# A change to a kernel

A Trainium2 kernel in Tile. Each change is traced through the code before it is run; then its result is given, and at the end why.

## The inputs

From the reference program:

~~~python
kernel_name = 'mk_conv_preact_d2_conv_nhwc768_6fa7ff'
def setup_inputs(seed: int = 0):
    np.random.seed(seed)
    _w = jnp.asarray
    def _rec_inputs():
        import jax
        import jax.numpy as jnp
        _gk = jax.random.key(seed)
        x = -0.0005963 + 1.001 * jax.random.normal(jax.random.fold_in(_gk, 1), (4, 32, 32, 768), jnp.float32)
        return x
    x = _rec_inputs()
    def _L0_conv_setup():
        import jax, jax.numpy as jnp
        import numpy as np
        NUM_HEADS = 12
        def _get_rel_pos(size: int, rel_pos: jnp.ndarray) -> jnp.ndarray:
            coords = jnp.arange(size)[:, None] - jnp.arange(size)[None, :] + (size - 1)
            return rel_pos[coords]
        key = jax.random.key(seed)
        ks = jax.random.split(key, 6)
        C = 768
        hd = C // NUM_HEADS
        H = W = 32
        x = jax.random.normal(ks[0], (4, H, W, C), dtype=jnp.float32)
        Wqkv = jax.random.normal(ks[1], (C, 3 * C), dtype=jnp.float32) * 0.02
        Wproj = jax.random.normal(ks[2], (C, C), dtype=jnp.float32) * 0.02
        bproj = jax.random.normal(ks[3], (C,), dtype=jnp.float32) * 0.02
        rel_pos_h = jax.random.normal(ks[4], (2 * H - 1, hd), dtype=jnp.float32) * 0.02
        rel_pos_w = jax.random.normal(ks[5], (2 * W - 1, hd), dtype=jnp.float32) * 0.02
        return {'x': x, 'Wqkv': Wqkv, 'Wproj': Wproj, 'bproj': bproj, 'rel_pos_h': rel_pos_h, 'rel_pos_w': rel_pos_w}
    _L0_conv_all = _L0_conv_setup()
    _L0_conv_in = {k: v for k, v in _L0_conv_all.items() if k in ('Wqkv', 'Wproj', 'bproj', 'rel_pos_h', 'rel_pos_w', )}
    del _L0_conv_all
    def _L1_conv_setup():
        import jax, jax.numpy as jnp
        import numpy as np
        NUM_HEADS = 12
        def _rel_index(size):
            return jnp.arange(size)[:, None] - jnp.arange(size)[None, :] + (size - 1)
        key = jax.random.key(seed)
        ks = jax.random.split(key, 7)
        B, H, W, C = (192, 14, 14, 768)
        d = C // NUM_HEADS
        L = 2 * 14 - 1
        return {'x': jax.random.normal(ks[0], (B, H, W, C), dtype=jnp.float32), 'qkv_w': jax.random.normal(ks[1], (3 * C, C), dtype=jnp.float32) * 0.02, 'qkv_b': jax.random.normal(ks[2], (3 * C,), dtype=jnp.float32) * 0.02, 'proj_w': jax.random.normal(ks[3], (C, C), dtype=jnp.float32) * 0.02, 'proj_b': jax.random.normal(ks[4], (C,), dtype=jnp.float32) * 0.02, 'rel_pos_h': jax.random.normal(ks[5], (L, d), dtype=jnp.float32) * 0.02, 'rel_pos_w': jax.random.normal(ks[6], (L, d), dtype=jnp.float32) * 0.02}
    _L1_conv_all = _L1_conv_setup()
    _L1_conv_in = {k: v for k, v in _L1_conv_all.items() if k in ('qkv_w', 'qkv_b', 'proj_w', 'proj_b', 'rel_pos_h', 'rel_pos_w', )}
    del _L1_conv_all
    return {
        "x": x,
        "L0_conv_Wqkv": _L0_conv_in["Wqkv"],
        "L0_conv_Wproj": _L0_conv_in["Wproj"],
        "L0_conv_bproj": _L0_conv_in["bproj"],
        "L0_conv_rel_pos_h": _L0_conv_in["rel_pos_h"],
        "L0_conv_rel_pos_w": _L0_conv_in["rel_pos_w"],
        "L1_conv_qkv_w": _L1_conv_in["qkv_w"],
        "L1_conv_qkv_b": _L1_conv_in["qkv_b"],
        "L1_conv_proj_w": _L1_conv_in["proj_w"],
        "L1_conv_proj_b": _L1_conv_in["proj_b"],
        "L1_conv_rel_pos_h": _L1_conv_in["rel_pos_h"],
        "L1_conv_rel_pos_w": _L1_conv_in["rel_pos_w"],
    }
~~~

## The kernel

This version passes the check below.

~~~python
from contextlib import ExitStack
import concourse.bass as bass
import concourse.tile as tile
from concourse import mybir
from concourse._compat import with_exitstack
from concourse.masks import make_identity
FP = mybir.dt.float32
AF = mybir.ActivationFunctionType
ALU = mybir.AluOpType
P = 128
B, HW, C = 4, 32, 768
S = HW * HW
NH, D = 12, 64
NC = C // P
NT = S // P
NG, GS = 32, C // 32
EPS = 1e-5
SCALE = D ** -0.5
HALF = 512
LAYERS = 2
NP = NH // 2
FULL = 2 * HW - 1
BIG = 3.0e38
@with_exitstack
def attention_blocks(ctx: ExitStack, tc: tile.TileContext, a: dict, out: bass.AP):
    nc = tc.nc
    PSUM = bass.MemoryType.PSUM
    const = ctx.enter_context(tc.tile_pool(name="const", bufs=1))
    wpool = ctx.enter_context(tc.tile_pool(name="weights", bufs=4))
    wopool = ctx.enter_context(tc.tile_pool(name="wo", bufs=2))
    xpool = ctx.enter_context(tc.tile_pool(name="x", bufs=7))
    apool = ctx.enter_context(tc.tile_pool(name="attn", bufs=7))
    qkpool = ctx.enter_context(tc.tile_pool(name="qk", bufs=2))
    vpool = ctx.enter_context(tc.tile_pool(name="v", bufs=2))
    scpool = ctx.enter_context(tc.tile_pool(name="sc", bufs=6))
    tbpool = ctx.enter_context(tc.tile_pool(name="tb", bufs=4))
    ptpool = ctx.enter_context(tc.tile_pool(name="pt", bufs=1))
    relpool = ctx.enter_context(tc.tile_pool(name="rel", bufs=2))
    iopool = ctx.enter_context(tc.tile_pool(name="io", bufs=2))
    small = ctx.enter_context(tc.tile_pool(name="small", bufs=4))
    dram = ctx.enter_context(tc.tile_pool(name="scratch", bufs=1, space=bass.MemoryType.DRAM))
    dram2 = ctx.enter_context(tc.tile_pool(name="scratch2", bufs=2, space=bass.MemoryType.DRAM))
    ps_s = ctx.enter_context(tc.tile_pool(name="ps_s", bufs=3, space=PSUM))
    ps_m = ctx.enter_context(tc.tile_pool(name="ps_m", bufs=2, space=PSUM))
    mid = [dram.tile([C, S], FP, tag=f"mid{b}", name=f"mid{b}") for b in range(B)]
    srcs = [[a["x"][b] for b in range(B)], mid]
    dsts = [mid, [out[b] for b in range(B)]]
    images = [(l, b) for l in range(LAYERS) for b in range(B)]
    NI = len(images)
    NPAIR = NI * NP
    xn_of, w_of, wo_of = {}, {}, {}
    def load_x(im):
        l, b = images[im]
        xn_of[im] = [xpool.tile([P, S], FP, tag="xn", name=f"xn_{im}_{c}") for c in range(NC)]
        for c in range(NC):
            nc.sync.dma_start(out=xn_of[im][c], in_=srcs[l][b][c * P : (c + 1) * P, :])
    def load_w(g):
        im, pair = divmod(g, NP)
        src = a[f"wqkv{images[im][0]}"][pair].rearrange("k p (c o) -> k p c o", c=NC)
        for which in range(3):
            w = wpool.tile([P, NC, P], FP, tag="w", name=f"w_{g}_{which}")
            w_of[g, which] = w
            nc.sync.dma_start(out=w, in_=src[which])
    load_x(0)
    load_w(0)
    ident = const.tile([P, P], FP, tag="ident", name="ident")
    make_identity(nc, ident)
    grp = const.tile([P, NC, NG], FP, tag="grp", name="grp")
    nc.gpsimd.memset(grp, 1.0 / GS)
    grpT = const.tile([NG, C], FP, tag="grpT", name="grpT")
    nc.gpsimd.memset(grpT, 1.0)
    for sign, base in ((1, 0), (-1, GS - 1)):
        nc.gpsimd.affine_select(
            out=grp, in_=grp, compare_op=ALU.is_ge, fill=0.0, base=base,
            pattern=[[sign * P, NC], [-sign * GS, NG]], channel_multiplier=sign,
        )
        nc.gpsimd.affine_select(
            out=grpT, in_=grpT, compare_op=ALU.is_ge, fill=0.0, base=base,
            pattern=[[sign, C]], channel_multiplier=-sign * GS,
        )
    tabs = []
    for l in range(LAYERS):
        tab = const.tile([P, 2, 2 * HW], FP, tag=f"tab{l}", name=f"tab{l}")
        nc.gpsimd.memset(tab, 0.0)
        for i, ax in enumerate("hw"):
            src = a[f"rel{ax}{l}"]
            n = src.shape[1]
            nc.sync.dma_start(out=tab[:, i, FULL - n : FULL], in_=src)
            if n < FULL:
                nc.gpsimd.tensor_copy(
                    tab[:, i, : FULL - n],
                    tab[:, i, FULL - n : FULL - n + 1].to_broadcast([P, FULL - n]),
                )
        nc.gpsimd.tensor_scalar(tab, tab, 1.0 / SCALE, None, ALU.mult)
        tabs.append(tab.rearrange("p a r -> p (a r)"))
    bo = []
    for l in range(LAYERS):
        t = const.tile([P, NC], FP, tag=f"bo{l}", name=f"bo{l}")
        nc.sync.dma_start(out=t, in_=a[f"bo{l}"])
        bo.append(t)
    bqkv = const.tile([P, 3, NP], FP, tag="bqkv", name="bqkv")
    nc.sync.dma_start(out=bqkv, in_=a["bqkv1"].rearrange("p (k n) -> p k n", k=3))
    nc.gpsimd.tensor_scalar(bqkv[:, 0, :], bqkv[:, 0, :], SCALE * SCALE, None, ALU.mult)
    mv_of = {}
    def norm_stats(im):
        xn = xn_of[im]
        mv = small.tile([P, NC, 2], FP, tag="mv", name=f"mv_{im}")
        mv_of[im] = mv
        for c in range(NC):
            st = small.tile([P, 2, 6], FP, tag="st", name=f"st_{im}_{c}")
            for i in range(2):
                nc.vector.bn_stats(st[:, i, :], xn[c][:, i * HALF : (i + 1) * HALF])
            nc.vector.bn_aggr(mv[:, c, :], st.rearrange("p i s -> p (i s)"))
    def group_mean(cols, name):
        t = ps_m.tile([P, HALF], FP, tag="m", name=f"gm_{name}")
        for c in range(NC):
            nc.tensor.matmul(
                t[0:NG, 0:1], lhsT=grp[:, c, :], rhs=cols(c), start=(c == 0), stop=(c == NC - 1)
            )
        return t[0:NG, 0:1]
    def to_channels(g, name):
        t = ps_m.tile([P, HALF], FP, tag="m", name=f"gb_{name}")
        for c in range(NC):
            nc.tensor.matmul(
                t[:, c : c + 1], lhsT=grpT[:, c * P : (c + 1) * P], rhs=g, start=True, stop=True
            )
        return t[:, 0:NC]
    def norm_apply(im):
        xn, mv, n = xn_of[im], mv_of[im], f"{im}"
        g = small.tile([NG, 4], FP, tag="g", name=f"g_{n}")
        mean = small.tile([P, NC], FP, tag="mean", name=f"mean_{n}")
        rstd = small.tile([P, NC], FP, tag="rstd", name=f"rstd_{n}")
        var = small.tile([P, NC], FP, tag="var", name=f"var_{n}")
        nc.vector.tensor_copy(g[:, 0:1], group_mean(lambda c: mv[:, c, 0:1], f"mean_{n}"))
        nc.vector.tensor_copy(mean, to_channels(g[:, 0:1], f"mean_{n}"))
        nc.vector.tensor_tensor(var, mv[:, :, 0], mean, ALU.subtract)
        nc.vector.tensor_tensor(var, var, var, ALU.mult)
        nc.vector.tensor_tensor(var, var, mv[:, :, 1], ALU.add)
        nc.vector.tensor_scalar(
            g[:, 1:2], group_mean(lambda c: var[:, c : c + 1], f"var_{n}"), EPS, None, ALU.add
        )
        nc.scalar.activation(g[:, 2:3], g[:, 1:2], AF.Sqrt)
        nc.vector.reciprocal(g[:, 3:4], g[:, 2:3])
        nc.vector.tensor_copy(rstd, to_channels(g[:, 3:4], f"rstd_{n}"))
        for c in range(NC):
            nc.vector.tensor_scalar(
                xn[c], xn[c], mean[:, c : c + 1], rstd[:, c : c + 1],
                ALU.subtract, ALU.mult,
            )
    qkv_of, v_of, rel_of, t_of = {}, {}, {}, {}
    def project_in(g, which, i):
        im, pair = divmod(g, NP)
        l = images[im][0]
        xn, w = xn_of[im], w_of[g, which]
        cols = slice(i * HALF, (i + 1) * HALF)
        if i == 0:
            pool, tag = (scpool, "sc") if which == 2 else (qkpool, "qk"[which])
            qkv_of[g, which] = pool.tile([P, S], FP, tag=tag, name=f"{'qkv'[which]}_{g}")
        to = qkv_of[g, which]
        t = ps_m.tile([P, HALF], FP, tag="m", name=f"pj_{g}_{which}_{i}")
        for c in range(NC):
            nc.tensor.matmul(
                t, lhsT=w[:, c, :], rhs=xn[c][:, cols],
                start=(c == 0), stop=(c == NC - 1),
            )
            if c < NC - 1:
                yield True
        bias = bqkv[:, which, pair : pair + 1]
        if which == 0:
            if l == 0:
                nc.scalar.activation(to[:, cols], t, AF.Copy, scale=SCALE)
            else:
                nc.scalar.activation(to[:, cols], t, AF.Identity, bias=bias, scale=SCALE * SCALE)
        elif l == 0:
            nc.vector.tensor_copy(to[:, cols], t)
        else:
            nc.vector.tensor_scalar(to[:, cols], t, bias, None, ALU.add)
        if which == 0:
            early.append(lambda: positions(g, i))
        if which == 2:
            late.append(lambda: turn_values(g, i))
        yield True
    def turn_values(g, i):
        if i == 0:
            v_of[g] = vpool.tile([P, NT, P], FP, tag="v", name=f"v_{g}")
        t = ps_m.tile([P, 4, P], FP, tag="m", name=f"vt_{g}_{i}")
        for j in range(4):
            at = 4 * i + j
            nc.tensor.transpose(t[:, j, :], qkv_of[g, 2][:, at * P : (at + 1) * P], ident)
        nc.scalar.copy(v_of[g][:, 4 * i : 4 * i + 4, :], t)
    def positions(g, i):
        l = images[g // NP][0]
        q = qkv_of[g, 0]
        if i == 0:
            t_of[g] = dram2.tile([2, S, P], FP, tag="tdr", name=f"tdr_{g}")
            rel_of[g] = relpool.tile([P, 2, 2, NT, HW], FP, tag="rel", name=f"rel_{g}")
        ps = ps_s.tile([P, 2, 4, P], FP, tag="s", name=f"tp_{g}_{i}")
        for j in range(4):
            for h in range(2):
                rows = slice(h * D, (h + 1) * D)
                at = 4 * i + j
                nc.tensor.matmul(
                    ps[:, h, j, :], lhsT=q[rows, at * P : (at + 1) * P], rhs=tabs[l][rows, :],
                    start=True, stop=True,
                )
        t = scpool.tile([P, 2, 4, P], FP, tag="sc", name=f"t_{g}_{i}")
        nc.scalar.copy(t, ps)
        td = t_of[g]
        for h in range(2):
            nc.sync.dma_start(
                out=td[h, i * HALF : (i + 1) * HALF, :].rearrange("(j p) r -> p j r", p=P),
                in_=t[:, h, :, :],
            )
        if i == 1:
            for h in range(2):
                for ax in range(2):
                    for y in range(4):
                        row = 32 * y * P + HW - 1 + 2 * HW * ax - (y if ax == 0 else 0)
                        src = bass.AP(
                            td.tensor, td[h].offset + row,
                            [[P - ax, HW], [4 * HW * P - (4 if ax == 0 else 0), NT], [1, HW]],
                        )
                        nc.sync.dma_start(out=rel_of[g][32 * y : 32 * y + 32, h, ax, :, :], in_=src)
    sc_of, tb_of, pt_of, attn_of = {}, {}, {}, {}
    def biases(g, n):
        rel = rel_of[g]
        for h in range(2):
            sc = scpool.tile([P, HW, HW], FP, tag="sc", name=f"sc_{g}_{n}_{h}")
            sc_of[g, n, h] = sc
            nc.gpsimd.tensor_tensor(
                sc, rel[:, h, 0, n, :].unsqueeze(2).to_broadcast([P, HW, HW]),
                rel[:, h, 1, n, :].unsqueeze(1).to_broadcast([P, HW, HW]), ALU.add,
            )
    def scores(g, n):
        q, k = qkv_of[g, 0], qkv_of[g, 1]
        ps = [ps_s.tile([P, S], FP, tag="s", name=f"s_{g}_{n}_{h}") for h in range(2)]
        for i in range(2):
            cols = slice(i * HALF, (i + 1) * HALF)
            for h in range(2):
                rows = slice(h * D, (h + 1) * D)
                nc.tensor.matmul(
                    ps[h][:, cols], lhsT=q[rows, n * P : (n + 1) * P], rhs=k[rows, cols],
                    start=True, stop=True,
                )
        st = small.tile([P, 3, 2], FP, tag="sm", name=f"sm_{g}_{n}")
        for h in range(2):
            sc = sc_of[g, n, h].rearrange("p y x -> p (y x)")
            nc.vector.tensor_tensor_reduce(
                out=sc, in0=ps[h], in1=sc, scale=-1.0, scalar=BIG, op0=ALU.add, op1=ALU.min,
                accum_out=st[:, 0, h : h + 1],
            )
            nc.scalar.activation(
                sc, sc, AF.Exp, bias=st[:, 0, h : h + 1], scale=-1.0,
                accum_out=st[:, 1, h : h + 1],
            )
        nc.vector.reciprocal(st[:, 2, :], st[:, 1, :])
        for h in range(2):
            sc = sc_of[g, n, h].rearrange("p y x -> p (y x)")
            nc.gpsimd.tensor_scalar(sc, sc, st[:, 2, h : h + 1], 1.0, ALU.mult, ALU.mult)
    def turn(g, n):
        half, quarter, j = n // 4, n // 2 % 2, n % 2
        for h in range(2):
            if n % 4 == 0:
                pt_of[g, half, h] = ptpool.tile(
                    [P, NT, 2, 4, 2 * HW], FP, tag=f"pt{h}", name=f"pt_{g}_{half}_{h}"
                )
            if j == 0:
                tb_of[h] = tbpool.tile([P, HW, 2, HW], FP, tag="tb", name=f"tb_{g}_{n}_{h}")
            tb, pt = tb_of[h], pt_of[g, half, h]
            nc.vector.transpose(tb[:, :, j, :], sc_of[g, n, h])
            if j == 1:
                for y in range(4):
                    for r in range(4):
                        nc.sync.dma_start(
                            out=pt[32 * y : 32 * y + 32, :, quarter, r, :],
                            in_=tb[32 * r : 32 * r + 32, y::4, :, :].rearrange("p k n i -> p k (n i)"),
                        )
    def weigh(g, half):
        if half == 0:
            attn_of[g] = apool.tile([P, S], FP, tag="attn", name=f"attn_{g}")
        av = ps_m.tile([P, HALF], FP, tag="m", name=f"av_{g}_{half}")
        for k in range(NT):
            for h in range(2):
                rows = slice(h * D, (h + 1) * D)
                nc.tensor.matmul(
                    av[rows, :], lhsT=v_of[g][:, k, rows],
                    rhs=pt_of[g, half, h][:, k].rearrange("p q r t -> p (q r t)"),
                    start=(k == 0), stop=(k == NT - 1),
                )
        for q in range(2):
            at = half * HALF + q * 2 * P
            nc.vector.tensor_copy(
                attn_of[g][:, at : at + 2 * P].rearrange("p (n r i) -> p r n i", n=2, r=4),
                av[:, q * 2 * P : (q + 1) * 2 * P].rearrange("p (r n i) -> p r n i", n=2, r=4),
            )
    def project_out(im, o, i):
        l, b = images[im]
        rows = slice(o * P, (o + 1) * P)
        cols = slice(i * HALF, (i + 1) * HALF)
        if i == 0:
            wo_of[im, o] = wopool.tile([P, NC, P], FP, tag="wo", name=f"wo_{im}_{o}")
            nc.sync.dma_start(
                out=wo_of[im, o], in_=a[f"wo{l}"][o].rearrange("p (c o) -> p c o", c=NC)
            )
        w = wo_of[im, o]
        res = iopool.tile([P, HALF], FP, tag="res", name=f"res_{im}_{o}_{i}")
        nc.sync.dma_start(out=res, in_=srcs[l][b][rows, cols])
        t = ps_m.tile([P, HALF], FP, tag="m", name=f"o_{im}_{o}_{i}")
        for c in range(NC):
            nc.tensor.matmul(
                t, lhsT=w[:, c, :], rhs=attn_of[im * NP + c][:, cols],
                start=(c == 0), stop=(c == NC - 1),
            )
            if c < NC - 1:
                yield True
        nc.vector.scalar_tensor_tensor(res, t, bo[l][:, o : o + 1], res, ALU.add, ALU.add)
        nc.sync.dma_start(out=dsts[l][b][rows, cols], in_=res)
        yield True
    early, late = [], []
    def run(todo):
        while todo:
            todo.pop(0)()
    def prepare(g):
        return [project_in(g, which, i) for which in range(3) for i in range(2)]
    def put_out(im):
        return [project_out(im, o, i) for o in range(NC) for i in range(2)]
    def take(groups, n):
        while groups and n:
            if next(groups[0], None) is None:
                groups.pop(0)
            else:
                n -= 1
    with tc.manual_schedule(engines={mybir.EngineType.PE}):
        norm_stats(0)
        norm_apply(0)
        todo = prepare(0)
        while todo:
            take(todo, 1)
            run(early)
        run(late)
        load_w(1)
        biases(0, 0)
        scores(0, 0)
        biases(0, 1)
        units = [(g, n) for g in range(NPAIR) for n in range(NT)]
        outs, todo = [], []
        for at, (g, n) in enumerate(units):
            im, pair = divmod(g, NP)
            last = pair == NP - 1
            if n == 0 and g + 1 < NPAIR:
                todo = prepare(g + 1)
            if outs and n == 2:
                todo = todo[:-4] + [x for i in range(4) for x in [outs[i], todo[i - 4]]] + outs[4:6]
                outs = outs[6:]
            if outs and n == 0 and pair == 1:
                todo = [x for i in range(3) for x in [outs[2 * i], outs[2 * i + 1], todo[i]]] + todo[3:]
                outs = []
            if n == 6 and pair == NP - 2 and im + 1 < NI:
                load_x(im + 1)
                norm_stats(im + 1)
            if n == 0 and last and im + 1 < NI:
                norm_apply(im + 1)
            if n == 2 and g + 2 < NPAIR:
                load_w(g + 2)
            run(early)
            if at + 1 < len(units):
                scores(*units[at + 1])
            if at + 2 < len(units):
                biases(*units[at + 2])
            ready = list(late)
            late.clear()
            turn(g, n)
            if not last or n > 1:
                take(todo, -(-6 * len(todo) // (NT - n)))
            if n % 4 == 1 and at > 4:
                weigh(*(units[at - 2][0], n // 4 ^ 1))
                if n == 1 and pair == 0:
                    outs = put_out(im - 1)
            run(ready)
            if n == NT - 1:
                take(todo, 6 * len(todo))
                run(early)
                run(late)
        weigh(NPAIR - 1, 1)
        outs = put_out(NI - 1)
        take(outs, 6 * len(outs))
def kernel(
    x, L0_conv_Wqkv, L0_conv_Wproj, L0_conv_bproj, L0_conv_rel_pos_h, L0_conv_rel_pos_w,
    L1_conv_qkv_w, L1_conv_qkv_b, L1_conv_proj_w, L1_conv_proj_b, L1_conv_rel_pos_h,
    L1_conv_rel_pos_w,
):
    import concourse.bacc as bacc
    import numpy as np
    from concourse.bass_utils import run_bass_kernel_spmd
    def by_pair(w):
        return w.reshape(NC, P, 3, NP, P).transpose(3, 2, 1, 0, 4).reshape(NP, 3, P, NC * P)
    def by_output(w):
        return w.reshape(NC, P, NC, P).transpose(2, 1, 0, 3).reshape(NC, P, NC * P)
    def table(r):
        r = np.asarray(r)[::-1].T
        return np.concatenate([r, r], axis=0)
    arrays = {
        "x": np.asarray(x).reshape(B, S, C).transpose(0, 2, 1),
        "wqkv0": by_pair(np.asarray(L0_conv_Wqkv)),
        "wqkv1": by_pair(np.asarray(L1_conv_qkv_w).T),
        "wo0": by_output(np.asarray(L0_conv_Wproj)),
        "wo1": by_output(np.asarray(L1_conv_proj_w).T),
        "bqkv1": np.asarray(L1_conv_qkv_b).reshape(3 * NP, P).T,
        "bo0": np.asarray(L0_conv_bproj).reshape(NC, P).T,
        "bo1": np.asarray(L1_conv_proj_b).reshape(NC, P).T,
        "relh0": table(L0_conv_rel_pos_h),
        "relw0": table(L0_conv_rel_pos_w),
        "relh1": table(L1_conv_rel_pos_h),
        "relw1": table(L1_conv_rel_pos_w),
    }
    arrays = {n: np.ascontiguousarray(v) for n, v in arrays.items()}
    nc = bacc.Bacc("TRN2", target_bir_lowering=False, num_devices=1)
    aps = {n: nc.dram_tensor(f"in_{n}", v.shape, FP, kind="ExternalInput").ap() for n, v in arrays.items()}
    out = nc.dram_tensor("out", (B, C, S), FP, kind="ExternalOutput").ap()
    with tile.TileContext(nc) as tc:
        attention_blocks(tc, aps, out)
    r = run_bass_kernel_spmd(nc, [{f"in_{n}": v for n, v in arrays.items()}], core_ids=[0])
    got = r.results[0]["out"]
    return np.ascontiguousarray(got.transpose(0, 2, 1)).reshape(B, HW, HW, C)
~~~

## The check

Each version is built for the chip and then run in the instruction-level simulator with its race detector on. The run must end, and the outputs must be finite and agree with the reference within bounds. A version can fail by a data race, a semaphore race, a deadlock, NaN or inf, wrong values, a read of memory that it has not written, or a refusal by the build. The simulator fills memory that was never written with NaN and refuses most reads of bytes that still belong to an earlier tile. Tile gives a tile its slot at its first write; tiles of one tag take their slots in the order in which the code first writes them, while other ready work may be reordered; a deadlock over slots is found when the kernel is built.

## Change 1, to the kernel above

~~~diff
--- before.py
+++ after.py
@@ -156,7 +156,9 @@
         if i == 0:
             pool, tag = (scpool, "sc") if which == 2 else (qkpool, "qk"[which])
             qkv_of[g, which] = pool.tile([P, S], FP, tag=tag, name=f"{'qkv'[which]}_{g}")
-        to = qkv_of[g, which]
+        to = qkv_of[g, which][:, cols]
+        if which == 2:
+            to = qkv_of[g, 2].rearrange("p (k j y) -> p y k j", y=4, k=NT)[:, 2 * i : 2 * i + 2]
         t = ps_m.tile([P, HALF], FP, tag="m", name=f"pj_{g}_{which}_{i}")
         for c in range(NC):
             nc.tensor.matmul(
@@ -165,20 +167,22 @@
             )
             if c < NC - 1:
                 yield True
+        if which == 2:
+            t = t.rearrange("p (y k j) -> p y k j", y=2, k=NT)
         bias = bqkv[:, which, pair : pair + 1]
         if which == 0:
             if l == 0:
-                nc.scalar.activation(to[:, cols], t, AF.Copy, scale=SCALE)
+                nc.scalar.activation(to, t, AF.Copy, scale=SCALE)
             else:
-                nc.scalar.activation(to[:, cols], t, AF.Identity, bias=bias, scale=SCALE * SCALE)
+                nc.scalar.activation(to, t, AF.Identity, bias=bias, scale=SCALE * SCALE)
         elif l == 0:
-            nc.vector.tensor_copy(to[:, cols], t)
+            nc.vector.tensor_copy(to, t)
         else:
-            nc.vector.tensor_scalar(to[:, cols], t, bias, None, ALU.add)
+            nc.vector.tensor_scalar(to, t, bias, None, ALU.add)
         if which == 0:
             early.append(lambda: positions(g, i))
-        if which == 2:
-            late.append(lambda: turn_values(g, i))
+        if which == 2 and i == 1:
+            late.extend([lambda: turn_values(g, 0), lambda: turn_values(g, 1)])
         yield True
     def turn_values(g, i):
         if i == 0:
@@ -192,33 +196,31 @@
         l = images[g // NP][0]
         q = qkv_of[g, 0]
         if i == 0:
-            t_of[g] = dram2.tile([2, S, P], FP, tag="tdr", name=f"tdr_{g}")
+            t_of[g] = dram2.tile([S, 2 * P], FP, tag="tdr", name=f"tdr_{g}")
             rel_of[g] = relpool.tile([P, 2, 2, NT, HW], FP, tag="rel", name=f"rel_{g}")
-        ps = ps_s.tile([P, 2, 4, P], FP, tag="s", name=f"tp_{g}_{i}")
+        ps = ps_s.tile([P, 4, 2, P], FP, tag="s", name=f"tp_{g}_{i}")
         for j in range(4):
             for h in range(2):
                 rows = slice(h * D, (h + 1) * D)
                 at = 4 * i + j
                 nc.tensor.matmul(
-                    ps[:, h, j, :], lhsT=q[rows, at * P : (at + 1) * P], rhs=tabs[l][rows, :],
+                    ps[:, j, h, :], lhsT=q[rows, at * P : (at + 1) * P], rhs=tabs[l][rows, :],
                     start=True, stop=True,
                 )
-        t = scpool.tile([P, 2, 4, P], FP, tag="sc", name=f"t_{g}_{i}")
-        nc.scalar.copy(t, ps)
+        t = scpool.tile([P, 4, 2 * P], FP, tag="sc", name=f"t_{g}_{i}")
+        nc.scalar.copy(t, ps.rearrange("p j h r -> p j (h r)"))
         td = t_of[g]
-        for h in range(2):
-            nc.sync.dma_start(
-                out=td[h, i * HALF : (i + 1) * HALF, :].rearrange("(j p) r -> p j r", p=P),
-                in_=t[:, h, :, :],
-            )
+        nc.scalar.dma_start(
+            out=td[i * HALF : (i + 1) * HALF, :].rearrange("(j p) r -> p j r", p=P), in_=t
+        )
         if i == 1:
             for h in range(2):
                 for ax in range(2):
                     for y in range(4):
-                        row = 32 * y * P + HW - 1 + 2 * HW * ax - (y if ax == 0 else 0)
+                        at = HW * y * 2 * P + h * P + HW - 1 + 2 * HW * ax - (y if ax == 0 else 0)
                         src = bass.AP(
-                            td.tensor, td[h].offset + row,
-                            [[P - ax, HW], [4 * HW * P - (4 if ax == 0 else 0), NT], [1, HW]],
+                            td.tensor, td.offset + at,
+                            [[2 * P - ax, HW], [P * 2 * P - (4 if ax == 0 else 0), NT], [1, HW]],
                         )
                         nc.sync.dma_start(out=rel_of[g][32 * y : 32 * y + 32, h, ax, :, :], in_=src)
     sc_of, tb_of, pt_of, attn_of = {}, {}, {}, {}
@@ -269,12 +271,11 @@
             tb, pt = tb_of[h], pt_of[g, half, h]
             nc.vector.transpose(tb[:, :, j, :], sc_of[g, n, h])
             if j == 1:
-                for y in range(4):
-                    for r in range(4):
-                        nc.sync.dma_start(
-                            out=pt[32 * y : 32 * y + 32, :, quarter, r, :],
-                            in_=tb[32 * r : 32 * r + 32, y::4, :, :].rearrange("p k n i -> p k (n i)"),
-                        )
+                for r in range(4):
+                    nc.sync.dma_start(
+                        out=pt[:, :, quarter, r, :].rearrange("(j y) k t -> j y k t", y=4),
+                        in_=tb[32 * r : 32 * r + 32].rearrange("j (y k) n i -> j y k (n i)", y=4),
+                    )
     def weigh(g, half):
         if half == 0:
             attn_of[g] = apool.tile([P, S], FP, tag="attn", name=f"attn_{g}")
@@ -367,8 +368,8 @@
                 scores(*units[at + 1])
             if at + 2 < len(units):
                 biases(*units[at + 2])
-            ready = list(late)
-            late.clear()
+            ready = late[:1]
+            del late[:1]
             turn(g, n)
             if not last or n > 1:
                 take(todo, -(-6 * len(todo) // (NT - n)))
@@ -380,7 +381,6 @@
             if n == NT - 1:
                 take(todo, 6 * len(todo))
                 run(early)
-                run(late)
         weigh(NPAIR - 1, 1)
         outs = put_out(NI - 1)
         take(outs, 6 * len(outs))
~~~

### Trace

1. The hunks, in order.
 - `project_in`: `to` becomes a view. For `which == 2` it is a permuted view of the "sc" staging tile, and `t` is viewed to match.
 - The `late` list: both `turn_values` calls are queued only after `i == 1`.
 - `positions`: DRAM tile `tdr` becomes `[S, 2 * P]`. PSUM tile `tp` (tag "s") becomes `[P, 4, 2, P]`, with `t` to match. One store on the scalar queue replaces two on sync, and the gather offsets are new.
 - `turn`: 4 DMAs replace 16, and `pt` partitions are viewed as `(j y)`.
 - Main loop: `ready = late[:1]`, and `run(late)` at `n == NT - 1` is removed.

2. Value permutation: do `v` and `pt` still agree on the key order?
 - `nc.vector.transpose` gives tb[32r+x, Y, n, i] = sc[32r+i, Y, x], for key 32Y + x.
 - The new DMA asks for pt partition 4j+y, index k, from tb[32r+j, Y = 8y+k], which is key 256y + 32k + j.
 - The staging write puts t column 256y' + 32k + j of half i into column 128k + 4j + (2i+y'). Its key is 512i + 256y' + 32k + j = 256(2i+y') + 32k + j.
 - `turn_values` transposes columns 128k..128k+127, so v[4j+y, k] holds key 256y + 32k + j.
 - First (y=0, k=0, j=0): key 0 on both sides. Middle (y=2, k=3, j=5): 613. Last (y=3, k=7, j=31): 1023. The intended maps agree.

3. Are the new copies legal? Both sides are [128, 2, 8, 32] with the partition in dim 0, and `t` is the only PSUM input. The output is fp32 in SBUF with free steps 1, 128 and 4. VectorE may do this. Half 0 writes y = 0, 1 and half 1 writes y = 2, 3, so all 1024 columns exist before either `turn_values` reads them.

4. Does `late` still deliver `v` in time?
 - Group 0: `run(late)` before the units empties both calls.
 - Ordinary group: the yields reach 5, 11, 16, 21, 26, 30, 36. The second value half therefore ends at n=6, and the calls run at n=7 and at the next n=0.
 - Pair 1 with `outs`: the half ends at n=7, so the calls run at the next n=0 and n=1.
 - The last pair of an image starts at n=2 and also ends at n=7.
 - The first reader is `weigh(g, 0)` at n=5. The `weigh` at n=1 reads the previous group's `v`, and bufs=2 holds both. This closes.

5. Could the longer-held staging tile deadlock the six "sc" slots?
 - At n=0 the live tiles are the staging tile, two of the current unit and two of the next, which makes five. The first bias tile takes the sixth slot.
 - The second bias tile needs the current unit's `turn` for h=0, which waits for none of these bias tiles.
 - The next `positions` tile comes from `run(early)` at n=2, after the staging tile's last reader at n=1. No cycle appears.

6. `tdr` addressing.
 - The row pitch is now 256, with h at offset 128.
 - For h=1, ax=1, y=3 the start is 24576 + 128 + 31 + 64 = 24799. The last element adds 31·255 + 7·32768 + 31, giving 262111, below 262144.
 - For ax=0, y=3, n=7 the column starts at 31 - 3 - 28 = 0.
 - Each query row gives its own 32 entries, as before. The move of the store to the scalar queue is covered by Tile's tracking of `td`.

7. PSUM in `positions`: which banks do the two heads write?
 - Before, `ps[:, h, j, :]` in `[P, 2, 4, P]` put h at byte 2048h. Head 0 filled the first bank and head 1 the second.
 - Now `ps[:, j, h, :]` has byte offset 1024j + 512h. j=0 h=0 is 0–511, j=0 h=1 is 512–1023, j=1 covers 1024–2047, and j=2 opens the second bank. Both heads now write each bank.
 - The operands are `q[rows, ...]` and `tabs[l][rows, :]`, with rows 0–63 for h=0 and 64–127 for h=1. The contraction uses 64 rows starting at 0 or 64, so the two heads are different row tiles of the array.
 - Each output has 128 partitions and 128 fp32 columns, so both heads touch all four quadrants of the bank.

8. Does anything order those two writes?
 - They are adjacent on the tensor queue: (j=0, h=0), (j=0, h=1), (j=1, h=0), and so on, with no wait on each other's completion.
 - The Trainium skill's page on TensorE says that matmuls in distinct row groups run concurrently, starting about 4 ns apart, although they finish in program order.
 - Its page "PSUM — Partial Sum Buffer" says that different row tiles may not access the same bank at once. Writes of four or more fp32 columns raise the collision error, and software must synchronise them. Disjoint columns do not help, because the unit is bank × quadrant.
 - Does Tile insert the wait? Its same-bank serialization covers pairs of two engines. Two TensorE instructions get queue order only, which is stated to be insufficient across row tiles.
 - `scores` alternates heads too, but its `ps[h]` are separate tiles. `weigh` splits column tiles with the full 128-row contraction. Only `positions` has the conflict.
 - It is reached on the first `positions(0, 0)`, within `prepare(0)`, on every schedule.

9. The `turn` DMA.
 - The destination view `"(j y) k t -> j y k t"` has dim 0 stepping four partitions and dim 1 stepping one partition.
 - The skill's page "DMA: Bandwidth & Descriptors" states that a non-leading SBUF dim that steps whole partitions builds but mis-addresses, since the partition comes from dim 0 only. Taken literally, partitions 4j+1..4j+3 of `pt` would not receive their data and `weigh` would read unwritten bytes.
 - Whether the builder folds j and y into one partition dim is not printed. This is a second danger, met later than step 8.

10. Weighing. The permutation, the `late` timing, the slots and the gather offsets hold up. The merged `tp` layout places two row tiles in one PSUM bank with nothing between them, from the first projection on. The `turn` destination is a possible later fault (wrong or unwritten data). The forecast is that the check stops on the PSUM bank conflict between the two heads' matmuls in `positions`.

Verdict before the run: it fails with a data race (chance of passing: 14 in 100).

### Result

The version failed with a data race.

~~~text
PsumBankConflict: PSUM bank conflict (core 0): PE WRITE(tp_0_0_243) and the earlier PE WRITE(tp_0_0_243) both use PSUM bank 0, partitions 0-31, and nothing orders them: the earlier instruction is PE instruction #31 and engine PE is only synchronized with PE instructions through #30. PSUM collision: two Tensor Engine matmuls from different row tiles (stationary operands at SBUF partitions 0 and 64, tiling mode 64x128) write the same PSUM bank quadrant (partitions 0-127 and 0-127) without ordering. The PE array runs different row tiles of one tiling mode concurrently; on trn2 this is NRT error 1004 (PSUM_COLLISION) at 4 or more fp32 columns per matmul and silently wrong sums at 1-2 columns.
Prior Instruction I-244 :  PE Matmult wait:S[Pool_49]>=11 out=[dt.float32@tp_0_0_243_set:[[1024, 128], [1, 128]]] in=[dt.float32@tab0_139_set:[[128, 64], [1, 128]], dt.float32@q_0_232_set:[[1024, 64], [1, 128]]] start_tensor_calc=True stop_tensor_calc=True tile_size=(64, 128) tile_position=(0, 0) 
Current Instruction I-245 :  PE Matmult out=[dt.float32@tp_0_0_243_set+128:[[1024, 128], [1, 128]]] in=[dt.float32@tab0_139_set+8192:[[128, 64], [1, 128]], dt.float32@q_0_232_set+65536:[[1024, 64], [1, 128]]] start_tensor_calc=True stop_tensor_calc=True tile_size=(64, 128) tile_position=(64, 0) 
~~~

## Trying a fix

Steps 7 and 8 found this fault: the message's `tp_0_0_243` is their `tp` tile. I-244 is j=0, h=0 at tile position (0, 0); I-245 is h=1 at (64, 0), output offset +128, in the same bank 0. Ordering reaches only #30, not #31.

~~~diff
--- before.py
+++ after.py
@@ -199,5 +199,5 @@
             t_of[g] = dram2.tile([S, 2 * P], FP, tag="tdr", name=f"tdr_{g}")
             rel_of[g] = relpool.tile([P, 2, 2, NT, HW], FP, tag="rel", name=f"rel_{g}")
-        ps = ps_s.tile([P, 4, 2, P], FP, tag="s", name=f"tp_{g}_{i}")
+        ps = ps_s.tile([P, 2, 4, P], FP, tag="s", name=f"tp_{g}_{i}")
         for j in range(4):
             for h in range(2):
@@ -205,9 +205,9 @@
                 at = 4 * i + j
                 nc.tensor.matmul(
-                    ps[:, j, h, :], lhsT=q[rows, at * P : (at + 1) * P], rhs=tabs[l][rows, :],
+                    ps[:, h, j, :], lhsT=q[rows, at * P : (at + 1) * P], rhs=tabs[l][rows, :],
                     start=True, stop=True,
                 )
         t = scpool.tile([P, 4, 2 * P], FP, tag="sc", name=f"t_{g}_{i}")
-        nc.scalar.copy(t, ps.rearrange("p j h r -> p j (h r)"))
+        nc.scalar.copy(t.rearrange("p j (h r) -> p h j r", h=2), ps)
         td = t_of[g]
         nc.scalar.dma_start(
~~~

Each head again fills its own 2048-byte bank, so the two row tiles never share one. The copy swaps h and j while writing SBUF, with free steps 128, 256 and 1, and the single merged store and its offsets stay. No slot or byte is added. The remaining risk is the `turn` destination of step 9, which this fault hid: its j and y steps, 4 and 1 partitions, could fold into one dimension of 128, which makes a pass more likely than not. Chance of passing: 70 in 100.

The patched version stopped with an error in the simulator.

~~~text
ValueError: pt_0_0_0_384: access pattern [[16384, 32], [512, 32], [1, 64]] at element offset 0, with 4-byte elements, spans bytes [0, 63744) of each partition, counted from the tensor's first byte there, but the tensor's bytes there are [0, 16384). On trn2 a run past the end does not wrap into the next partition: it lands on whatever is allocated after the tensor in the same one. Keep the access inside the tensor, or allocate one tensor that covers the whole range
~~~

### A second try, on top of the first

The run shows the bank fault gone and the danger of step 9, which it hid, now real. In `pt_0_0_0_384` a partition holds 8·2·4·64 = 4096 elements, or 16384 bytes. The changed `turn` view makes j step four partitions, 16384 elements. Its y step of 4096 equals eight k steps of 512, so y and k become [512, 32]. That runs to 31·512 + 64 = 15936 elements, or 63744 bytes. The line with `"(j y) k t -> j y k t"` set it off. A repair must keep y out of later dimensions, so each y needs its own DMA. Using partition 32y + j keeps the destination's partitions adjacent, as in the passing kernel. The staging view must then put key 256y + 32k + j in column 128k + 32y + j. The source keeps its adjacent Y = 8y + k. No other printed DMA puts a partition step in a later dimension.

~~~diff
--- before.py
+++ after.py
@@ -159,5 +159,5 @@
         to = qkv_of[g, which][:, cols]
         if which == 2:
-            to = qkv_of[g, 2].rearrange("p (k j y) -> p y k j", y=4, k=NT)[:, 2 * i : 2 * i + 2]
+            to = qkv_of[g, 2].rearrange("p (k y j) -> p y k j", y=4, k=NT)[:, 2 * i : 2 * i + 2]
         t = ps_m.tile([P, HALF], FP, tag="m", name=f"pj_{g}_{which}_{i}")
         for c in range(NC):
@@ -272,9 +272,10 @@
             nc.vector.transpose(tb[:, :, j, :], sc_of[g, n, h])
             if j == 1:
-                for r in range(4):
-                    nc.sync.dma_start(
-                        out=pt[:, :, quarter, r, :].rearrange("(j y) k t -> j y k t", y=4),
-                        in_=tb[32 * r : 32 * r + 32].rearrange("j (y k) n i -> j y k (n i)", y=4),
-                    )
+                for y in range(4):
+                    for r in range(4):
+                        nc.sync.dma_start(
+                            out=pt[32 * y : 32 * y + 32, :, quarter, r, :],
+                            in_=tb[32 * r : 32 * r + 32, 8 * y : 8 * y + 8].rearrange("j k n i -> j k (n i)"),
+                        )
     def weigh(g, half):
         if half == 0:
~~~

Each destination now spans 7·512 + 64 = 3648 elements, 14592 bytes, from an offset of at most 256 + 3·64 = 448 elements, so it stays within the 16384 bytes of its partition. The four y values cover all 128 partitions. Both `pt` and `v` hold key 256y + 32k + j at partition 32y + j, index k, so the sums agree. The DMA count returns to 16, while each source block of 512 elements stays contiguous. The remaining risks are a slot cycle over "sc", which step 5 ruled out, and the new gather offsets, which step 6 checked. Chance of passing: 88 in 100.

The patched version passed the check.

The pass confirms the two patches together: the bank fault and the `pt` overrun are gone, and `v` and `pt` agree on the new key order; the version was not run on a chip. It is a cure that gives up the merging of 16 `turn` DMAs into 4. "so each y needs its own DMA" is too strong: the blocking could also be done on the DRAM side.

## Why change 1 failed

The deciding rule is in the message and on the Trainium skill's PSUM page: different row tiles may not write one bank at once, and software must order them. Queue order on TensorE is not enough. Before the change, the head index outermost in `[P, 2, 4, P]` gave each head its own bank.

The second fault has its own rule. In an SBUF-side DMA access pattern only dim 0 selects partitions. A later step of whole partitions is applied inside the partition, past the end of the tensor's row. The original `turn` sliced `pt[32 * y : 32 * y + 32, ...]`, with partitions in dim 0 alone.

A chip would be harmed by the first fault: the PSUM page measured error 1004 for such writes at four or more fp32 columns, and there are 128 here.

The trace in hindsight. The forecast named the right fault, and steps 7 and 8 decided it.

Step 9 decided the second fault. Its doubt about `"(j y) k t -> j y k t"` on the SBUF tile `pt` was borne out once the bank fault was gone: j and y were not folded into one partition dimension. The first try weighed that danger and left the line in place, betting on the fold.

The recounts agree: yields 5, 11, 16, 21, 26, 30, 36 in step 4, and last element 262111 below 262144 in step 6. The key map of step 2 held as an intention; the patched version replaces it, with partition 32y + j in place of 4j + y on both sides.

To carry over. When a change reorders the dimensions of a PSUM tile that matmuls with operands at different start partitions fill, recompute each output's byte offset and check that no two row tiles write the same bank and quadrant unordered. When it merges DMAs, check also that no SBUF-side view steps partitions outside dim 0.
